# A change to a kernel

A Trainium2 kernel in raw Bass. Each change is traced through the code before it is run; then its result is given, and at the end why.

## The inputs

The reference program's inputs, by name, type and shape:

~~~text
x: float32 [8, 128, 128]
ctx_768: float32 [8, 128, 96]
mask_BxS_bf1: bool [8, 128]
mask_BxS2_bf1: bool [8, 128]
mask_BxS2_bk0: bool [8, 128]
L0_attn_Wq: float32 [128, 1024]
L0_attn_Wk: float32 [128, 1024]
L0_attn_Wv: float32 [128, 1024]
L0_attn_Wo: float32 [1024, 128]
L0_xattn_Wq: float32 [128, 512]
L0_xattn_Wk: float32 [96, 512]
L0_xattn_Wv: float32 [96, 512]
L0_xattn_Wout: float32 [512, 128]
L0_xattn_bout: float32 [128]
L0_ffn_router_w: float32 [8, 128]
L0_ffn_w1: float32 [8, 128, 512]
L0_ffn_b1: float32 [8, 512]
L0_ffn_w2: float32 [8, 512, 128]
L0_ffn_b2: float32 [8, 128]
L1_attn_Wq: float32 [16, 128, 64]
L1_attn_Wk: float32 [16, 128, 64]
L1_attn_Wv: float32 [16, 128, 64]
L1_attn_proj_w: float32 [128, 1024]
L1_attn_proj_b: float32 [128]
L1_xattn_Wq: float32 [128, 128]
L1_xattn_Wk: float32 [96, 128]
L1_xattn_Wv: float32 [96, 128]
L1_xattn_W_film_in: float32 [128, 256]
L1_xattn_b_film_in: float32 [256]
L1_xattn_W_film_out: float32 [128, 256]
L1_xattn_b_film_out: float32 [256]
L1_xattn_g_norm_in: float32 [128]
L1_xattn_b_norm_in: float32 [128]
L1_xattn_g_norm_out: float32 [128]
L1_xattn_b_norm_out: float32 [128]
L1_xattn_g_ffn: float32 [128]
L1_xattn_b_ffn: float32 [128]
L1_xattn_W1: float32 [128, 512]
L1_xattn_b1: float32 [512]
L1_xattn_W2: float32 [512, 128]
L1_xattn_b2: float32 [128]
L1_xattn_log_dt: float32 [128]
L1_xattn_A_re: float32 [128, 64]
L1_xattn_A_im: float32 [128, 64]
L1_xattn_C_re: float32 [128, 64]
L1_xattn_C_im: float32 [128, 64]
L1_xattn_D_skip: float32 [128]
L1_xattn_mod_gate: float32 []
L1_ffn_wqkv: float32 [2, 128, 1536]
L1_ffn_q_scale: float32 [2, 64]
L1_ffn_k_scale: float32 [2, 64]
L1_ffn_wo: float32 [2, 512, 128]
L1_ffn_ln_g: float32 [2, 128]
L1_ffn_ln_b: float32 [2, 128]
L1_ffn_w1: float32 [2, 128, 682]
L1_ffn_b1: float32 [2, 682]
L1_ffn_w2: float32 [2, 341, 128]
L1_ffn_b2: float32 [2, 128]
L2_attn_Wq: float32 [128, 128]
L2_attn_bq: float32 [128]
L2_attn_Wk: float32 [128, 128]
L2_attn_bk: float32 [128]
L2_attn_Wv: float32 [128, 128]
L2_attn_bv: float32 [128]
L2_attn_Wo: float32 [128, 128]
L2_attn_bo: float32 [128]
L2_attn_rel_k_emb: float32 [257, 8]
L2_attn_rel_v_emb: float32 [257, 8]
L2_xattn_Wq: float32 [128, 128]
L2_xattn_Wk: float32 [96, 128]
L2_xattn_Wv: float32 [96, 128]
L2_xattn_Wo: float32 [128, 128]
L2_ffn_gate_w: float32 [128, 8]
L2_ffn_w1: float32 [8, 128, 512]
L2_ffn_w2: float32 [8, 512, 128]
L3_attn_Wq_down: float32 [128, 1024]
L3_attn_Wk_down: float32 [128, 1024]
L3_attn_Wv_down: float32 [128, 1024]
L3_attn_Wq_up_c: float32 [64, 4]
L3_attn_Wq_up_e: float32 [64, 4]
L3_attn_Wk_up_c: float32 [64, 4]
L3_attn_Wk_up_e: float32 [64, 4]
L3_attn_Wv_up: float32 [64, 8]
L3_attn_Wc: float32 [128, 128]
L3_xattn_ln_x_g: float32 [96]
L3_xattn_ln_x_b: float32 [96]
L3_xattn_ln_l_g: float32 [128]
L3_xattn_ln_l_b: float32 [128]
L3_xattn_qn_g: float32 [64]
L3_xattn_kn_g: float32 [64]
L3_xattn_Wq: float32 [128, 128]
L3_xattn_Wkv: float32 [256, 96]
L3_xattn_Wlkv: float32 [256, 128]
L3_xattn_Wo: float32 [128, 128]
L3_xattn_bo: float32 [128]
L3_ffn_w_g: float32 [128, 8]
L3_ffn_c_fc: float32 [8, 128, 512]
L3_ffn_c_proj: float32 [8, 512, 128]
~~~

## The kernel

This version passes the check below. Parts that the changes do not touch are left out, as marked.

~~~python
import itertools
from contextlib import ExitStack
import numpy as np
import concourse.bass as bass
from concourse import mybir
LAYERS = (0, 1, 2, 3, 4, 5, 6, 7, 8, 9, 10, 11)
ALU = mybir.AluOpType
ACT = mybir.ActivationFunctionType
F32 = mybir.dt.float32
BF16 = mybir.dt.bfloat16
AX_X = mybir.AxisListType.X
ds = bass.ds
P = 128
B = 8
PAIRS = B // 2
D = 128
CTX = 96
BANK = 512
# ... lines 19 to 21 left out
    def __init__(self, sem, names, base=0):
        self.sem, self.names, self.now, self.base = sem, list(names), 0, base
        self.last_turn, self.left_out = None, []
        assert len(set(self.names)) == len(self.names)
    def leave_out(self, turn, names):
        self.last_turn, self.left_out = turn, [n for n in names if n in self.names]
    def turn(self):
        return len(self.names)
# ... lines 30 to 42 left out
    def at(self, name, it=0):
        place = self.names.index(name)
        if isinstance(it, int) and it == self.last_turn:
            place -= sum(n in self.left_out for n in self.names[:place])
        return (it + 1) * len(self.names) + (self.base + place + 1)
class Core:
    def __init__(self, nc, ctx):
        self.nc, self.ctx, self.counts = nc, ctx, {}
        self.ln_sem = {n: self.sem(f"ln_{n}") for n in ("dve", "pool", "pe", "act")}
        self.ln_passed = dict.fromkeys(self.ln_sem, 0)
    def sbuf(self, name, shape, dt=F32):
        return self.ctx.enter_context(self.nc.sbuf_tensor(name, shape, dt))
    def sem(self, name):
        return self.ctx.enter_context(self.nc.semaphore(name))
    def marks(self, name, names):
        return Marks(self.sem(name), names)
    def count(self, name):
        if name not in self.counts:
            self.counts[name] = Count(self.sem(name))
        self.counts[name].base = self.counts[name].raised
        return self.counts[name]
    def loop_marks(self, name, names, loops):
        count = self.count(name)
# ... lines 66 to 74 left out
    def load_table(self, func):
        self.nc.scalar.activation(self.unused[:, :], self.ones[:, 0:1], func)
# ... lines 77 to 81 left out
    def __init__(self, tensor):
        self.tensor, self.at = tensor, 0
    def take(self, *shape):
        n = int(np.prod(shape))
        ap = self.tensor[:, self.at:self.at + n]
        self.at += n
        assert self.at <= self.tensor.shape[1], self.at
        if len(shape) == 2:
            ap = ap.rearrange("p (a b) -> p a b", a=shape[0])
        if len(shape) == 3:
            ap = ap.rearrange("p (a b c) -> p a b c", a=shape[0], b=shape[1])
        return ap
def for_heads(bias, n=4):
    return bias.unsqueeze(1).broadcast_to([bias.shape[0], n, bias.shape[1]])
def layer_l0_xattn(core, tag, w):
    nc, ps, norm = core.nc, core.ps, NormInBlock(core)
    H, K = 8, 64
    CH = H * K // P
# ... lines 100 to 105 left out
    shift, prob = c.take(2, BANK), c.take(H, P)
# ... lines 107 to 110 left out
    half = lambda h: slice(h * BANK, h * BANK + BANK)
    (ones_set, x_out, biased, filled, emptied, scores, tops, shifted, turned, exped, valued, inverse, normed, added) = (
        core.count(n) for n in (
            "ones_set", "x_out", "x_biased", "bank_filled", "bank_emptied", "attn_scores", "attn_tops", "attn_shifted",
            "attn_turned", "attn_exped", "attn_valued", "attn_inverse", "attn_normed", "attn_added"))
    TURNS = range(-1, B + 2)
    first = [("k", 0, i) for i in range(CH)] + [("v", 0), ("q", 0, 0), ("q", 0, 1)]
# ... lines 118 to 126 left out
    with nc.Block(tag, no_gpsimd_drain=True) as block:
# ... lines 128 to 288 left out
class Count:
    def __init__(self, sem):
        self.sem, self.raised, self.base = sem, 0, 0
    def up(self, by=1):
        self.raised += by
        return by
    def at(self, n, by=1):
        return self.base + (n + 1) * by
class NormInBlock:
    EVENTS = ("stats", "aggr", "eps", "rstd", "xn", "turned")
    def __init__(self, core, src=None, out=None, earlier=None):
        self.core, self.nc = core, core.nc
        self.src, self.out = core.x if src is None else src, core.xn if out is None else out
        self.halves = 0 if earlier is None else earlier.halves + 2
        counts = [core.count(f"norm_{n}") for n in self.EVENTS] if earlier is None else earlier.counts
        self.counts = counts
        self.stats, self.aggr, self.eps, self.rstd, self.xn, self.turned = counts
    def batch(self, count, b):
        return count.at(self.halves * (B // 2) + b)
    def half(self, count, h):
        return count.at(self.halves + h)
    def dve_stats(self, dve, h):
        nc, core, half = self.nc, self.core, B // 2
# ... lines 312 to 321 left out
        core, half = self.core, B // 2
# ... lines 323 to 327 left out
    def dve(self, dve):
        for h in range(2):
            self.dve_stats(dve, h)
        for h in range(2):
            self.dve_xn(dve, h)
    def pool(self, pool, h):
        core, half = self.core, B // 2
        pool.wait_ge(self.eps.sem, self.half(self.eps, h))
        rows = slice(half * h, half * h + half)
        self.nc.gpsimd.tensor_tensor(core.ln_rstd[:, rows], core.ln_ve[:, rows], core.ln_half[:, rows], ALU.pow) \
            .then_inc(self.rstd.sem, self.rstd.up())
    def pe(self, pe, h, bank):
        for b in range(B // 2 * h, B // 2 * (h + 1)):
            pe.wait_ge(self.xn.sem, self.batch(self.xn, b))
            t = self.nc.tensor.transpose(self.core.ps[bank][:, b % 4 * P:(b % 4 + 1) * P], self.out[:, b, :],
                                         self.core.ident[:, :])
        t.then_inc(self.turned.sem, self.turned.up())
class SmallHeads:
    STEPS = 2 * B
    EVENTS = ("scores", "tops", "shifted", "turned", "exped", "valued", "outs", "back", "inverse", "normed",
              "turned_out", "outT", "projected", "added")
    def __init__(self, core, c, wo, more=None, o=None):
        self.core, self.nc, self.wo = core, core.nc, wo
# ... lines 351 to 356 left out
        self.prob = self.take_prob(c)
# ... lines 358 to 488 left out
    def act(self, act, scale):
        for p in range(self.STEPS + 3):
            if p < self.STEPS:
                self.act_exp(act, p, scale)
            if p % 2 == 0 and 0 <= (p - 4) // 2 < B:
                self.act_outT(act, (p - 4) // 2, 7)
            if p % 2 == 0 and 0 <= (p - 2) // 2 < B:
                self.act_outs(act, (p - 2) // 2)
def layer_l2_xattn(core, tag, w):
    nc, ps, norm = core.nc, core.ps, NormInBlock(core)
# ... lines 499 to 502 left out
    ones_set, keys_made, values_made, keys_out, keys_read, keys_out1, values_out, x_out, queries_made, queries_out = (
        core.count(n) for n in ("ones_set", "keys_made", "values_made", "keys_out", "keys_read",
                                                "keys_out1", "values_out", "x_out", "queries_made", "queries_out"))
    half = lambda h: slice(h * BANK, h * BANK + BANK)
    made = lambda bank: ps[bank][:, :].rearrange("p (b h d) -> p b h d", b=4, h=16)
    with nc.Block(tag, no_gpsimd_drain=True) as block:
        @block.gpsimd
        def _(pool):
            nc.gpsimd.memset(sm.vaug[:, :, :, 8:9], 1.0).then_inc(ones_set.sem, ones_set.up())
            for h in range(2):
                norm.pool(pool, h)
            pool.wait_ge(keys_read.sem, keys_read.at(0))
            for i in range(4):
                nc.gpsimd.tensor_scalar(sm.km[:, i, half(1)], keys, of_four[:, i:i + 1], None, ALU.mult) \
                    .then_inc(keys_out1.sem, keys_out1.up())
# ... lines 518 to 576 left out
def layer_l3_attn(core, tag, w):
    nc, ps, norm = core.nc, core.ps, NormInBlock(core)
    c = Carve(core.scratch)
    down = [w.take(8, P) for _ in range(3)]
# ... lines 581 to 586 left out
    (ones_set, eff_made, eff_out, x_out, made, rotated, k_summed, q_summed, keys_out, values_made, values_out) = (
        core.count(n) for n in ("ones_set", "eff_made", "eff_out", "x_out", "made", "rotated",
                                                "k_summed", "q_summed", "keys_out", "values_made", "values_out"))
    half = lambda h: slice(h * BANK, h * BANK + BANK)
    ORDER = (("k", eff_k[:, 0, :]), ("ks", eff_k[:, 1, :]), ("q", eff_q[:, 0, :]), ("qs", eff_q[:, 1, :]))
    with nc.Block(tag, no_gpsimd_drain=True) as block:
# ... lines 593 to 683 left out
class Link:
    def __init__(self, eng, chain):
        self.eng, self.chain, self.n = eng, chain, 0
    def __call__(self, *instructions):
        for ins in instructions:
            ins.then_inc(self.chain.sem, self.chain.up())
            self.n += 1
        self.eng.wait_ge(self.chain.sem, self.chain.at(self.n - 1))
def unit(m, name, n, it, units):
    return m.at(f"{name}{n % units}", it if n >= 0 else it - 1)
class Route:
    BANK_OF_SCORES = 7
    def __init__(self, core, tag, c, w):
        self.core, self.nc, self.tag = core, core.nc, tag
        self.wr, self.tri = w.take(8), w.take(P)
        self.gates, self.val, self.prob = c.take(8, B), c.take(B, 8), c.take(B, 8)
        self.spare, self.top, self.col, self.total = c.take(B, 16), c.take(B, 8), c.take(B), c.take(B)
        self.picks, self.before = [c.take(B, 8) for _ in range(2)], [c.take(B, 8) for _ in range(2)]
        self.chain, self.scored, self.shifted, self.exped, self.picked, self.counted, self.done = (
            core.count(f"route_{n}") for n in ("chain", "logits", "shifted", "exp", "picks", "counts", "by_token"))
    def scores(self, n=0):
        at = 64 * n
        return self.core.ps[self.BANK_OF_SCORES][:, at:at + 64]
    def by_batch(self, ap):
        return ap.rearrange("p (b e) -> p b e", e=8)
    def pe(self, pe):
        for b in range(B):
            mm = self.nc.tensor.matmul(self.scores()[:, b * 8:(b + 1) * 8], self.core.xnT[:, b * P:(b + 1) * P], self.wr,
                                       start=True, stop=True)
        mm.then_inc(self.scored.sem, self.scored.up())
    def pe_counts(self, pe):
        pass
    def act(self, act):
        act.wait_ge(self.shifted.sem, self.shifted.at(0))
        self.nc.scalar.activation(self.prob, self.prob, ACT.Exp).then_inc(self.exped.sem, self.exped.up())
    def dve_shift(self, dve, link):
        nc, scores = self.nc, self.by_batch(self.scores())
# ... lines 721 to 724 left out
    def dve(self, dve):
        nc, prob, pick = self.nc, self.prob, self.picks[0]
        link = Link(dve, self.chain)
        self.dve_shift(dve, link)
        dve.wait_ge(self.exped.sem, self.exped.at(0))
        link(nc.vector.tensor_reduce(self.col, prob, AX_X, ALU.add))
        link(nc.vector.reciprocal(self.col, self.col))
        link(nc.vector.tensor_tensor(prob, prob, over_experts(self.col), ALU.mult))
        pick_top(nc, link, prob, self.spare, self.top, pick, 2, -1.0)
        link(nc.vector.tensor_tensor(pick, pick, prob, ALU.mult))
        link(nc.vector.tensor_tensor(self.total, self.top[:, :, 0], self.top[:, :, 1], ALU.add))
# ... lines 736 to 744 stand in the diff
            self.nc.tensor.matmul(self.scores(k), self.tri, self.picks[k].rearrange("p b e -> p (b e)"),
                                  start=True, stop=False)
            mm = self.nc.tensor.matmul(self.scores(k), self.core.ones[:, :],
# ... lines 748 to 765 stand in the diff
            link(nc.vector.tensor_tensor(before[0][:, b, :], before[0][:, b - 1, :], first[:, b - 1, :], ALU.add))
        link(nc.vector.tensor_tensor(before[1][:, 0, :], before[0][:, B - 1, :], first[:, B - 1, :], ALU.add))
        for b in range(1, B):
            v = nc.vector.tensor_tensor(before[1][:, b, :], before[1][:, b - 1, :], second[:, b - 1, :], ALU.add)
# ... lines 770 to 782 stand in the diff
    E, HC = 8, 4
    UNITS, COUNTS_AT, ASIDE_AT = 2 * E, 2, 4
    UP_BANKS, Y_BANKS = (0, 1, 2, 3), (4, 5, 6)
    wa, wb = [c.take(HC * P) for _ in range(2)], [c.take(HC, D) for _ in range(2)]
    hT = [c.take(HC, BANK) for _ in range(2)]
    half = lambda h: slice(h * BANK, h * BANK + BANK)
    x_out, up_made, up_out, down_made, added = (core.count(n) for n in (
        "x_out", "expert_up", "expert_act", "expert_down", "expert_added"))
    loads = [core.count(f"expert_weights{s}") for s in range(2)]
    with nc.Block(tag, no_gpsimd_drain=True) as block:
        @block.sync
        def _(sp):
            for e in range(E):
                if e >= 2:
                    sp.wait_ge(down_made.sem, down_made.at(2 * (e - 2) + 1))
                load = loads[e % 2]
                sp.dma_start(wa[e % 2], w1[e]).then_inc(load.sem, load.up(16))
                sp.dma_start(wb[e % 2].rearrange("p c d -> p (c d)"), w2[e]).then_inc(load.sem, load.up(16))
        @block.gpsimd
        def _(pool):
            for h in range(2):
                norm.pool(pool, h)
            if other is not None:
                pool.wait_ge(norm.xn.sem, norm.batch(norm.xn, B - 1))
                for h in range(2):
                    other.pool(pool, h)
        @block.tensor
        def _(pe):
            def up(u):
                e, h = u // 2, u % 2
                if h == 0:
                    pe.wait_ge(loads[e % 2].sem, loads[e % 2].at(e // 2, 32))
                for i in range(HC):
                    if u > 0:
                        pe.wait_ge(up_out.sem, up_out.at((u - 1) * HC + i))
                    nc.tensor.matmul(ps[UP_BANKS[i]][:, :], wa[e % 2][:, i * P:(i + 1) * P], core.xnT[:, half(h)],
                                     start=True, stop=True).then_inc(up_made.sem, up_made.up())
            def down(u):
                e, h = u // 2, u % 2
                pe.wait_ge(up_out.sem, up_out.at(u * HC + HC - 1))
                if u >= 3:
                    pe.wait_ge(added.sem, added.at(u - 3))
                for t in range(4):
                    for i in range(HC):
                        mm = nc.tensor.matmul(ps[Y_BANKS[u % 3]][:, t * P:(t + 1) * P], hT[h][:, i, t * P:(t + 1) * P],
# ... lines 828 to 856 left out
        def _(dve):
# ... lines 858 to 863 left out
            for u in range(UNITS):
# ... lines 865 to 867 left out
                if u >= 2:
                    dve.wait_ge(added.sem, added.at(u - 2))
# ... lines 870 to 874 left out
                v.then_inc(added.sem, added.up())
def pe_logits(core, pe, tag, wr, done):
    pe.wait_ge(*core.w_loaded[tag])
    for b in range(B):
        mm = core.nc.tensor.matmul(core.ps[0][:, b * 8:(b + 1) * 8], core.xnT[:, b * P:(b + 1) * P], wr,
                                   start=True, stop=True)
    mm.then_inc(done.sem, done.up())
def over_experts(col):
    return col.unsqueeze(2).broadcast_to([P, B, 8])
def dve_softmax(core, dve, link, prob, col, logits_done, shifted, exp_done, done):
# ... lines 885 to 888 left out
    nc.vector.tensor_tensor(prob, logits, over_experts(col), ALU.subtract).then_inc(shifted.sem, shifted.up())
# ... lines 890 to 892 left out
    nc.vector.tensor_tensor(prob, prob, over_experts(col), ALU.mult).then_inc(done.sem, done.up())
    dve.wait_ge(done.sem, done.at(0))
# ... lines 895 to 899 left out
    link(m)
    link(nc.vector.memset(top[:, :, k:8], low))
    for b in range(B):
        m = nc.vector.match_replace(spare[:, b, :], top[:, b, :], spare[:, b, :], low)
    link(m)
    link(nc.vector.tensor_tensor(out, values, spare[:, :, 0:8], ALU.not_equal))
def layer_l2_ffn(core, tag, w, w1, w2):
    c = Carve(core.scratch)
# ... lines 908 to 915 stand in the diff
    CAP = int(P * 2.0 / E) + 1
    N = B * CAP
    PARTS = ((0, 3), (3, 6), (6, 8))
    c = Carve(core.scratch)
    wr, b1, b2, tri, order = w.take(E), w.take(E, HC), w.take(E), w.take(P), w.take(CAP)
    placed, scored = w.take(B, E, CAP), w.take(B, E, CAP)
    given = [w.take(B, P)[0:CAP * (last - first)] for first, last in PARTS]
    wa, wb = c.take(E, HC * P), c.take(E, HC, D)
    taken, yT = c.take(E, B, CAP), c.take(B, E, CAP)
    hT = [c.take(HC, N) for _ in range(2)]
    y = c.take(B, D)
    prob, col, mask, place = c.take(B, E), c.take(B), c.take(B, E), c.take(B, E)
    own, left, top = c.take(P)[0:64, :], c.take(P)[0:64, :], c.take(8)[0:64, :]
    UP_BANKS, DOWN_BANKS, TURN_BANK, OUT_BANKS = (0, 1, 2), (3, 4), 5, (6, 7)
    half = lambda h: slice(h * BANK, h * BANK + BANK)
    flat = lambda ap: ap.rearrange("p a b -> p (a b)")
    (chain, logits_done, shifted, exp_done, ready, turned, chosen, back, masked, counted, x_out, weights_loaded, found,
     weighed, gathered, copied, up, gelu, down, down_out, filled, emptied, spread, added) = (
        core.count(n) for n in (
            "route_chain", "route_logits", "route_shifted", "route_exp", "route_by_token", "route_by_expert",
            "route_chosen", "route_gates", "route_picks", "route_counts", "x_out", "rows_loaded", "attn_tops",
            "attn_shifted", "attn_scores", "qk_out", "attn_projected", "attn_exped", "attn_valued", "attn_outs",
            "bank_filled", "bank_emptied", "attn_turned", "attn_added"))
    turns = [("given", k, h) for k in range(3) for h in range(2)] + [("out", k, h) for k in range(3) for h in range(2)]
    at = {1: {0: turns[0], 1: turns[1]}, 2: {0: turns[2], 1: turns[3]}, 3: {0: turns[4], 1: turns[5]},
          5: {0: turns[6], 1: turns[7]}, 7: {0: turns[8], 1: turns[9]}, 9: {0: turns[10], 1: turns[11]}}
    spread_at = {6: 0, 8: 1, 10: 2}
    with nc.Block(tag, no_gpsimd_drain=True) as block:
        @block.sync
        def _(sp):
            for n in range(2):
                four = slice(4 * n, 4 * n + 4)
                sp.dma_start(wa[:, four, :], w1[four].rearrange("e p f -> p e f")) \
                    .then_inc(weights_loaded.sem, weights_loaded.up(16))
                sp.dma_start(wb[:, four].rearrange("p e c d -> p e (c d)"), w2[four].rearrange("e p f -> p e f")) \
                    .then_inc(weights_loaded.sem, weights_loaded.up(16))
        @block.gpsimd
        def _(pool):
            for h in range(2):
                norm.pool(pool, h)
            pool.wait_ge(weighed.sem, weighed.at(3))
            conv_kernels(core, pool, 2)
        @block.tensor
        def _(pe):
# ... lines 960 to 981 left out
            def turn(task):
                kind, k, h = task
# ... lines 984 to 986 left out
                first, last = PARTS[k]
# ... lines 988 to 1047 left out
        def _(dve):
# ... lines 1049 to 1067 left out
            spots = [a.rearrange("p b e c -> p (b e) c") for a in (placed, scored)]
# ... lines 1069 to 1078 left out
            def empty(task):
                kind, k, h = task
# ... lines 1081 to 1102 left out
def layer_l0_attn(core, tag, w):
    nc, ps, norm = core.nc, core.ps, NormInBlock(core)
    CH, K = 8, 64
    c = Carve(core.scratch)
    wqT, wo, wk, wvT = w.take(CH, P), w.take(CH, D), w.take(CH * P), w.take(CH, P)
    both = c.take(2 * CH, D)
    ek, ekT, us, gg, mm = c.take(CH, P), c.take(CH * P), c.take(CH * P), c.take(CH, D), c.take(D)
    top, tot, inv = c.take(2, CH), c.take(2, CH), c.take(2, CH)
    K_BANKS, T_BANKS, U_BANKS, G_BANKS = (0, 1), (2, 3), (4, 5), (6, 7)
    half = lambda h: slice(h * BANK, h * BANK + BANK)
# ... lines 1113 to 1115 left out
     sums_act, heads_made, inverse, scaled, joined, joined_out, projected, added) = (
        core.count(n) for n in (
            "x_out", "keys_out1", "keys_out", "keys_made", "attn_tops", "attn_exped", "attn_turned", "qk_out",
            "exped_left", "queries_made", "queries_out", "attn_shifted", "attn_scores", "attn_inverse", "attn_normed",
            "attn_valued", "attn_outs", "attn_projected", "attn_added"))
    with nc.Block(tag, no_gpsimd_drain=True) as block:
        @block.gpsimd
        def _(pool):
            for h in range(2):
                norm.pool(pool, h)
            conv_kernels(core, pool, 0)
# ... lines 1127 to 1265 left out
def layer_l1_attn(core, tag, w):
    nc, ps, norm = core.nc, core.ps, NormInBlock(core)
    H, K, UNITS, STEPS = 16, 64, B // 2, 2 * B
# ... lines 1269 to 1275 left out
    shift, prob = c.take(2, BANK), c.take(8, P)
# ... lines 1277 to 1280 left out
    tokens = lambda ap: ap.rearrange("p (b t) -> p b t", b=2)
    rows = lambda n: slice(K * n, K * n + K)
    half = lambda h: slice(h * BANK, h * BANK + BANK)
    (ones_set, x_out, filled, emptied, stored, loaded0, loaded1, scores, tops, shifted, turned, exped, valued, inverse,
     normed, added) = (
        core.count(n) for n in (
            "ones_set", "x_out", "bank_filled", "bank_emptied", "v_stored", "v_loaded0", "v_loaded1",
            "attn_scores", "attn_tops", "attn_shifted", "attn_turned", "attn_exped", "attn_valued", "attn_inverse",
            "attn_normed", "attn_added"))
# ... lines 1290 to 1302 left out
    with nc.Block(tag, no_gpsimd_drain=True) as block:
# ... lines 1304 to 1329 left out
        def _(pe):
# ... lines 1331 to 1336 left out
            def project(u, m):
# ... lines 1338 to 1342 left out
                else:
                    weight, first = (wq, 4 * (m - 4)) if m < 8 else (wk, 4 * (m - 8))
# ... lines 1345 to 1353 left out
            for n in TURNS:
# ... lines 1355 to 1363 left out
                if 0 <= n + 1 < STEPS:
                    u, first = (n + 1) // 4, (n + 1) % 4 * 4
# ... lines 1366 to 1494 left out
    def __init__(self, core, out):
        super().__init__(core, out=out)
        self.first, self.chained = core.count("norm_first"), core.count("chained")
    def pool(self, pool, h):
        core, tt, rows = self.core, self.nc.gpsimd.tensor_tensor, slice(B // 2 * h, B // 2 * (h + 1))
# ... lines 1500 to 1502 left out
        link = Link(pool, self.chained)
# ... lines 1504 to 1509 left out
def layer_l3_xattn(core, tag, w):
    nc, ps = core.nc, core.ps
    H, K, STEPS = 2, 64, B // 2
# ... lines 1513 to 1521 left out
    shift, prob = c.take(2, BANK), c.take(8, P).rearrange("p (h n) t -> p h n t", h=2)
# ... lines 1523 to 1997 left out
def layer_l1_ffn(core, tag, w):
    nc, ps = core.nc, core.ps
    DEPTH, HID, H, K, HF = 2, 341, 8, 64, D // 2
    WIDTHS = [P, P, HID - 2 * P]
    CHUNKS = len(WIDTHS)
# ... lines 2003 to 2005 left out
    GATED_BANKS, DOWN_BANK = (((0, 1), (2, 3), (0, 1)), ((2, 3), (6, 7), (2, 3))), (5, 1)
# ... lines 2007 to 2207 left out
            def down(d, h):
                pe.wait_ge(gated.sem, gated.at(chunk_at(d, h, CHUNKS - 1)))
                for t in range(4):
                    for i, m in enumerate(WIDTHS):
                        mm = nc.tensor.matmul(ps[DOWN_BANK[h]][:, t * P:(t + 1) * P], hT[h][0:m, i, t * P:(t + 1) * P],
                                              w2[d][0:m, i, :], start=(i == 0), stop=(i == CHUNKS - 1))
                mm.then_inc(down_made.sem, down_made.up())
# ... lines 2215 to 2391 left out
            def add(d, g):
                dve.wait_ge(projected.sem, projected.at(g))
                if d > 0:
                    dve.wait_ge(joined.sem, joined.at(2 * (d - 1) + g % 8 // 4))
                nc.vector.tensor_tensor(res[:, g % 8, :], res[:, g % 8, :], ps[O_BANKS[1]][:, Y_AT:Y_AT + D], ALU.add) \
                    .then_inc(added.sem, added.up())
# ... lines 2398 to 2492 left out
SSM = 64
TAPS = 16
SEGMENTS = P // TAPS
# ... lines 2496 to 2527 left out
def conv_kernels(core, pool, part):
    nc, s = core.nc, core.ssm
    N, R, S = SSM, TAPS, SEGMENTS
# ... lines 2531 to 2534 left out
    wa = c.take(S, 2 * N)
# ... lines 2536 to 2582 left out
class StateSpace:
    def __init__(self, core):
# ... lines 2585 to 2594 left out
def top_attention(core, tag, c, spare, toe, wq, wk, wv, film, film_bias, gate, g_in, b_in, u, scale_out, shift_out):
    nc, ps, norm = core.nc, core.ps, NormInBlock(core)
    H, K, TOP = 4, 32, 32
# ... lines 2598 to 2621 left out
        def _(sp):
            sp.dma_start(core.conv_dram.ap(), core.conv_kp).then_inc(taps.sem, 16)
            sp.wait_ge(taps.sem, taps.base + 16)
            CHN = 16
            for n in range(D // CHN):
                src = bass.AP(tensor=core.conv_dram.ap().tensor, offset=n * CHN * 2 * P,
                              ap=[[1, P], [2 * P, CHN], [1, P]])
                sp.dma_start(toe[:, n * CHN:(n + 1) * CHN, :], src).then_inc(rows.sem, 16)
# ... lines 2630 to 2836 left out
def state_space_out(core, tag, c, toe, u, scale_out, shift_out, w1, w2, b1, b2, gf, bf, g_out, b_out):
    nc, ps = core.nc, core.ps
    GROUPS, HC = D // 16, 4
    mid = NormInBlock(core, c.take(B, D), core.xn)
    y = mid.src
    last = NormInBlock(core, u, core.xn, earlier=mid)
    turns = c.take(2 * 4, P)
    hT = [toe[:, 16 * n:16 * n + 16, :].rearrange("p (i a) t -> p i (a t)", i=HC) for n in range(2)]
# ... lines 2845 to 2851 left out
    with nc.Block(tag, no_gpsimd_drain=True) as block:
# ... lines 2853 to 2922 left out
        def _(dve):
# ... lines 2924 to 2938 left out
            for h in range(2):
# ... lines 2940 to 2942 left out
                nc.vector.tensor_tensor(part, part, ps[4 + h][:, :], ALU.add).then_inc(summed.sem, summed.up())
                dve.wait_ge(summed.sem, summed.at(h))
# ... lines 2945 to 2947 left out
                dve.wait_ge(last.xn.sem, last.batch(last.xn, B // 2 * h + B // 2 - 1))
# ... lines 2949 to 2951 left out
                nc.vector.tensor_tensor(core.x[:, in_half(h), :], core.x[:, in_half(h), :], part, ALU.add) \
                    .then_inc(added.sem, added.up())
def layer_l1_xattn(core, tag, w):
# ... lines 2955 to 2957 left out
    w1, w2, b1, b2, gf, bf = w.take(4 * P), w.take(4, D), w.take(4), w.take(D), w.take(1), w.take(1)
# ... lines 2959 to 2965 left out
def wide(*parts):
    out = []
    for a in parts:
        a = np.asarray(a)
        a = a.reshape(a.shape[0], -1)
        out.append(np.pad(a, ((0, P - a.shape[0]), (0, 0))))
    return np.ascontiguousarray(np.concatenate(out, 1))
def rows(a):
    a = np.asarray(a)
    return a.reshape(-1, P, a.shape[-1]).transpose(1, 0, 2).reshape(P, -1)
def lay_weights(i):
    g = {k: np.asarray(v) for k, v in i.items()}
    every = lambda a: np.broadcast_to(a[None], (P, a.shape[0]))
    lay = {}
    lay["l0_xattn"] = wide(g["L0_xattn_Wq"], g["L0_xattn_Wk"], g["L0_xattn_Wv"],
                           rows(g["L0_xattn_Wout"]), every(g["L0_xattn_bout"]))
    of_four = (np.arange(P)[:, None] % 32 // 8 == np.arange(4)[None, :]).astype(np.float32)
# ... lines 2983 to 2989 stand in the diff
    heads = lambda a: a.transpose(1, 0, 2).reshape(D, 16 * 64)
    proj = g["L1_attn_proj_w"].T.reshape(16, 64, D).transpose(1, 0, 2)
    lay["l1_attn"] = wide(*[heads(g[f"L1_attn_W{n}"]) for n in "qkv"], np.concatenate([proj, proj]),
                          g["L1_attn_proj_b"][:, None])
    twice = lambda a: np.concatenate([a, a])[:, None]
    lkv = g["L3_xattn_Wlkv"].T
    lay["l3_xattn"] = wide(g["L3_xattn_Wq"].T, lkv, g["L3_xattn_Wkv"].T, g["L3_xattn_Wo"].T, every(g["L3_xattn_bo"]),
                           *[g[f"L3_xattn_ln_{n}"][:, None] for n in ("x_g", "x_b", "l_g", "l_b")],
                           twice(g["L3_xattn_qn_g"]), twice(g["L3_xattn_kn_g"]))
    parts = [*xpos_tables(), np.eye(P, k=1, dtype=np.float32)]
# ... lines 3000 to 3019 left out
    placed = np.where(of_four > 0, g[n + "bq"][:, None], 0).astype(np.float32)
# ... lines 3021 to 3060 left out
def build(nc, x_in, ctx_in, ctxk_in, masks_in, text_in, ssm_in, out, weights, experts):
    names = [LAYER_NAMES[n] for n in LAYERS]
    with ExitStack() as ctx:
# ... lines 3064 to 3078 left out
        core.scratch = core.sbuf("scratch", [P, SCRATCH])
        wbuf = [core.sbuf(f"weights{n}", [P, WEIGHTS]) for n in range(2)]
        core.conv_kp = core.sbuf("conv_kernels_sb", [P, 2 * P])[:, :]
        core.ssm = StateSpace(core)
        core.unused = core.sbuf("unused", [P, 1])
        core.ln_half = core.sbuf("ln_half", [P, B])
        core.ident_bf, core.causal_bf = core.sbuf("ident_bf", [P, P], BF16), core.sbuf("causal_bf", [P, P], BF16)
        core.band_bf = core.sbuf("band_bf", [P, P], BF16)
        core.ones_bf = core.sbuf("ones_bf", [P, P], BF16)
        core.key_bias, core.lat_key_bias = core.sbuf("key_bias", [P, B * P], BF16), core.sbuf("lat_bias", [P, B, 2 * P], BF16)
        core.ps = [ctx.enter_context(nc.psum_tensor(f"bank{n}", [P, BANK], F32)) for n in range(8)]
# ... lines 3090 to 3101 stand in the diff
            eng.dma_start(wbuf[n % 2][:, 0:width], weights[name]).then_inc(buffer_loaded[n % 2], 16)
        with nc.Block("start", no_gpsimd_drain=True) as block:
            @block.sync
            def _(sp):
                sp.dma_start(core.ssm.inputs, ssm_in).then_inc(core.ssm.loaded, 16)
                sp.dma_start(wbuf[0][:, 0:FIRST], weights[names[0]][:, 0:FIRST]).then_inc(core.first_loaded, 16)
                sp.dma_start(core.x[:, :, :], x_in.rearrange("b s d -> s b d")).then_inc(core.x_loaded, 16)
                sp.dma_start(wbuf[0][:, FIRST:first_width], weights[names[0]][:, FIRST:]).then_inc(buffer_loaded[0], 16)
                sp.dma_start(core.ctxT[:CTX, :], ctx_in).then_inc(core.inputs_loaded, 16)
                sp.dma_start(core.mask_bytes[:, :], masks_in.broadcast_to([P, 2 * B * P])) \
# ... lines 3112 to 3117 stand in the diff
            @block.vector
            def _(dve):
# ... lines 3120 to 3125 stand in the diff
                nc.gpsimd.memset(core.ident_bf[:, :], 0.0).then_inc(constants, 1)
                nc.gpsimd.memset(core.causal_bf[:, :], 0.0).then_inc(constants, 1)
                nc.gpsimd.memset(core.band_bf[:, :], 0.0).then_inc(constants, 1)
                pool.wait_ge(constants, 3)
                nc.gpsimd.affine_select(out=core.ident_bf[:, :], in_=core.ident_bf[:, :], compare_op=ALU.not_equal,
                                        fill=1.0, base=0, pattern=[[-1, P]], channel_multiplier=1)
                nc.gpsimd.affine_select(out=core.causal_bf[:, :], in_=core.causal_bf[:, :], compare_op=ALU.is_ge,
                                        fill=-FAR, base=0, pattern=[[-1, P]], channel_multiplier=1)
                nc.gpsimd.affine_select(out=core.band_bf[:, :], in_=core.band_bf[:, :], compare_op=ALU.is_ge,
                                        fill=-FAR, base=0, pattern=[[-1, P]], channel_multiplier=1) \
                    .then_inc(constants, 1)
                pool.wait_ge(constants, 4)
                nc.gpsimd.affine_select(out=core.band_bf[:, :], in_=core.band_bf[:, :], compare_op=ALU.is_ge,
                                        fill=-FAR, base=64, pattern=[[1, P]], channel_multiplier=-1)
                nc.gpsimd.memset(core.ident[:, :], 0.0).then_inc(prepared, 1)
# ... lines 3141 to 3153 left out
        with nc.Block("finish", no_gpsimd_drain=True) as block:
            @block.sync
            def _(sp):
                sp.dma_start(out.rearrange("b s d -> s b d"), core.x[:, :, :]).then_inc(stored, 16)
                sp.wait_ge(stored, 16)
# ... lines 3159 to 3163 left out
def kernel(**inputs):
# ... lines 3165 to 3175 left out
    lay = lay_weights(g)
# ... lines 3177 to 3189 left out
~~~

## The check

Each version is built for the chip and then run in the instruction-level simulator with its race detector on. The run must end, and the outputs must be finite and agree with the reference within bounds. A version can fail by a data race, a semaphore race, a deadlock, NaN or inf, wrong values, a read of memory that it has not written, or a refusal by the build. The simulator fills memory that was never written with NaN and refuses most reads of bytes that still belong to an earlier tile.

## Change 1, to the kernel above

~~~diff
--- before.py
+++ after.py
@@ -736,9 +736,21 @@
         link(nc.vector.reciprocal(self.total, self.total))
         nc.vector.tensor_tensor(self.gates.rearrange("p e b -> p b e"), pick, over_experts(self.total), ALU.mult) \
             .then_inc(self.done.sem, self.done.up())
-class RouteWithCapacity(Route):
+class RouteToPlaces(Route):
     CAP = int(2 * 1.25 * B * P // 8)
     CAP += CAP % 2
+    FIRST, LAST = 2, 7
+    ROWS = (LAST - FIRST) * CAP
+    def __init__(self, core, tag, c, w):
+        super().__init__(core, tag, c, w)
+        n = self.LAST - self.FIRST
+        self.first_row, self.unread = w.take(2 * B, n), w.take(2 * B)
+        self.both = c.take(2 * B, 8)
+        self.picks = [self.both[:, B * k:B * k + B, :] for k in range(2)]
+        self.spots, self.row, self.given = c.take(2 * B, n), c.take(2 * B), c.take(2 * B)
+        self.placed, self.sourced = core.count("route_chosen"), core.count("route_gates")
+    def by_choice(self, ap):
+        return ap.rearrange("p (k e) -> p k e", e=8)
     def pe_counts(self, pe):
         pe.wait_ge(self.picked.sem, self.picked.at(0))
         for k in range(2):
@@ -748,18 +760,14 @@
                                        self.before[k].rearrange("p b e -> p (b e)"), start=False, stop=True)
         mm.then_inc(self.counted.sem, self.counted.up())
     def dve(self, dve):
-        nc, val, prob, before = self.nc, self.val, self.prob, self.before
+        nc, val, prob, before, both = self.nc, self.val, self.prob, self.before, self.both
         first, second = self.picks
-        link = Link(dve, self.chain)
+        some = slice(self.FIRST, self.LAST)
+        link = self.link = Link(dve, self.chain)
         self.dve_shift(dve, link)
         link(nc.vector.tensor_copy(val, self.by_batch(self.scores())))
         pick_top(nc, link, val, self.spare, self.top, second, 2, -3.0e38)
         pick_top(nc, link, val, self.spare, self.top, first, 1, -3.0e38)
-        dve.wait_ge(self.exped.sem, self.exped.at(0))
-        link(nc.vector.tensor_tensor(prob, prob, second, ALU.mult))
-        link(nc.vector.tensor_reduce(self.total, prob, AX_X, ALU.add))
-        link(nc.vector.reciprocal(self.total, self.total))
-        link(nc.vector.tensor_tensor(prob, prob, over_experts(self.total), ALU.mult))
         link(nc.vector.tensor_tensor(second, second, first, ALU.subtract))
         link(nc.vector.memset(before[0][:, 0, :], 0.0))
         for b in range(1, B):
@@ -770,13 +778,33 @@
             if b < B - 1:
                 link(v)
         v.then_inc(self.picked.sem, self.picked.up())
+        dve.wait_ge(self.exped.sem, self.exped.at(0))
+        link(nc.vector.tensor_tensor(val, first, second, ALU.add))
+        link(nc.vector.tensor_tensor(prob, prob, val, ALU.mult))
+        link(nc.vector.tensor_reduce(self.total, prob, AX_X, ALU.add))
+        link(nc.vector.reciprocal(self.total, self.total))
+        link(nc.vector.tensor_tensor(prob, prob, over_experts(self.total), ALU.mult))
         dve.wait_ge(self.counted.sem, self.counted.at(0))
+        counts = self.by_choice(self.core.ps[self.BANK_OF_SCORES][:, 0:2 * B * 8])
+        link(nc.vector.scalar_tensor_tensor(out=both, in0=counts, scalar=self.CAP + 0.5, in1=both, op0=ALU.is_lt,
+                                            op1=ALU.mult))
+        link(nc.vector.tensor_tensor(self.spots, counts[:, :, some], self.first_row, ALU.add))
+        link(nc.vector.tensor_tensor(self.spots, self.spots, both[:, :, some], ALU.mult))
+        link(nc.vector.tensor_reduce(self.row, self.spots, AX_X, ALU.add))
+        link(nc.vector.tensor_tensor(self.row, self.row, self.unread, ALU.add))
+        nc.vector.tensor_copy(self.core.places[:, :], self.row).then_inc(self.placed.sem, self.placed.up())
+        link(nc.vector.tensor_tensor(val, first, second, ALU.add))
+        nc.vector.tensor_tensor(self.gates.rearrange("p e b -> p b e"), val, prob, ALU.mult) \
+            .then_inc(self.done.sem, self.done.up())
+    def dve_sources(self, dve):
+        nc, both = self.nc, self.both
+        some = slice(self.FIRST, self.LAST)
+        link = self.link
+        link(nc.vector.tensor_scalar(self.core.sources[:, :], self.row, self.ROWS - 1.0, None, ALU.min))
         for k in range(2):
-            link(nc.vector.scalar_tensor_tensor(out=self.picks[k], in0=self.by_batch(self.scores(k)),
-                                                scalar=self.CAP + 0.5, in1=self.picks[k], op0=ALU.is_lt, op1=ALU.mult))
-        link(nc.vector.tensor_tensor(first, first, second, ALU.add))
-        nc.vector.tensor_tensor(self.gates.rearrange("p e b -> p b e"), first, prob, ALU.mult) \
-            .then_inc(self.done.sem, self.done.up())
+            link(nc.vector.tensor_tensor(self.spots[:, B * k:B * k + B, :], self.picks[k][:, :, some],
+                                         self.prob[:, :, some], ALU.mult))
+        nc.vector.tensor_reduce(self.given, self.spots, AX_X, ALU.add).then_inc(self.sourced.sem, self.sourced.up())
 def mixture(core, tag, c, w1, w2, act_func, route, aside=None):
     nc, ps, x, norm = core.nc, core.ps, core.x, NormInBlock(core)
     other = None if aside is None else NormInBlock(core, aside, aside, earlier=norm)
@@ -908,8 +936,202 @@
     mixture(core, tag, c, w1, w2, ACT.Gelu_apprx_tanh, Route(core, tag, c, w),
             aside=core.ctxk)
 def layer_l3_ffn(core, tag, w, w1, w2):
+    nc, ps, x, norm = core.nc, core.ps, core.x, NormInBlock(core)
+    E, HC = 8, 4
     c = Carve(core.scratch)
-    mixture(core, tag, c, w1, w2, ACT.Gelu, RouteWithCapacity(core, tag, c, w))
+    route = RouteToPlaces(core, tag, c, w)
+    CAP, FIRST, LAST, ROWS = route.CAP, route.FIRST, route.LAST, route.ROWS
+    TILES = -(-ROWS // P)
+    dense = lambda experts: [(e, h) for e in experts for h in range(2)]
+    jobs = dense(range(FIRST)) + [(e, None) for e in range(FIRST, LAST)] + dense(range(LAST, E))
+    A, Z = 2 * FIRST, 2 * FIRST + LAST - FIRST
+    COUNTS_AT = 1
+    UP_BANKS, Y_BANKS, TURN_BANK = (0, 1, 2, 3), (4, 5, 6), 7
+    wa, wb = c.take(E, HC * P), c.take(E, HC, D)
+    hT = [c.take(HC, BANK) for _ in range(2)]
+    taken, takenT = c.take(TILES, D), c.take(TILES * P)
+    made, back = [c.take(3, D) for _ in range(2)], c.take(2 * B, D)
+    half = lambda h: slice(h * BANK, h * BANK + BANK)
+    flat = lambda ap: ap.rearrange("p a b -> p (a b)")
+    groups = [slice(g, min(g + 4, TILES)) for g in range(0, TILES, 4)]
+    x_out, up_made, up_out, down_made, added, filled, emptied = (core.count(n) for n in (
+        "x_out", "expert_up", "expert_act", "expert_down", "expert_added", "bank_filled", "bank_emptied"))
+    loads = [core.count(f"expert_weights{n}") for n in range(2)] + [core.count("rows_loaded")]
+    load_of = lambda e: loads[min(e, 2)]
+    put, stored = core.count("rows_put"), core.count("rows_stored")
+    fetched = [core.count(f"rows_fetched{g}") for g in range(4)]
+    returned = [core.count(f"rows_returned{g}") for g in range(4)]
+    N = lambda j: BANK if jobs[j][1] is not None else CAP
+    with nc.Block(tag, no_gpsimd_drain=True) as block:
+        @block.sync
+        def _(sp):
+            for e in range(2):
+                sp.dma_start(wa[:, e, :], w1[e]).then_inc(loads[e].sem, loads[e].up(16))
+                sp.dma_start(flat(wb[:, e]), w2[e]).then_inc(loads[e].sem, loads[e].up(16))
+            for rest in (slice(2, 5), slice(5, 8)):
+                sp.dma_start(wa[:, rest, :], w1[rest].rearrange("e p f -> p e f")) \
+                    .then_inc(loads[2].sem, loads[2].up(16))
+                sp.dma_start(wb[:, rest].rearrange("p e c d -> p e (c d)"), w2[rest].rearrange("e p f -> p e f")) \
+                    .then_inc(loads[2].sem, loads[2].up(16))
+            sp.wait_ge(put.sem, put.at(2 * B - 1, 16))
+            for g, tiles in enumerate(groups):
+                sp.dma_start(taken[:, tiles, :], core.taken_dram[tiles.start * P:tiles.stop * P, :]
+                             .rearrange("(t p) d -> p t d", p=P)).then_inc(fetched[g].sem, fetched[g].up(16))
+            for j in range(A, Z):
+                s = j - A
+                sp.wait_ge(added.sem, added.at(j))
+                sp.dma_start(core.made_dram[s * CAP:s * CAP + 2 * P, :].rearrange("(t p) d -> p t d", p=P),
+                             made[s % 2][:, 0:2, :]).then_inc(stored.sem, stored.up(16))
+                sp.dma_start(core.made_dram[s * CAP + 2 * P:s * CAP + CAP, :], made[s % 2][0:CAP - 2 * P, 2, :]) \
+                    .then_inc(stored.sem, stored.up(16))
+        @block.gpsimd
+        def _(pool):
+            for h in range(2):
+                norm.pool(pool, h)
+            pool.wait_ge(core.taken_cleared, 16)
+            pool.wait_ge(norm.xn.sem, norm.batch(norm.xn, B - 1))
+            pool.wait_ge(route.placed.sem, route.placed.at(0))
+            for b in range(B):
+                for k in range(2):
+                    n = B * k + b
+                    nc.gpsimd.indirect_dma_start(core.taken_dram, bass.IndirectOffsetOnAxis(core.places[:, n:n + 1], 0),
+                                                 core.xn[:, b, :], None).then_inc(put.sem, put.up(16))
+            pool.wait_ge(route.sourced.sem, route.sourced.at(0))
+            pool.wait_ge(stored.sem, stored.at(2 * (LAST - FIRST) - 1, 16))
+            for b in range(B):
+                for k in range(2):
+                    n = B * k + b
+                    nc.gpsimd.indirect_dma_start(back[:, n, :], None, core.made_dram,
+                                                 bass.IndirectOffsetOnAxis(core.sources[:, n:n + 1], 0)) \
+                        .then_inc(returned[b // 2].sem, returned[b // 2].up(16))
+        @block.tensor
+        def _(pe):
+            def up(j):
+                e, h = jobs[j]
+                pe.wait_ge(load_of(e).sem, load_of(e).at(0, 32) if e < 2 else load_of(e).at(0, 64))
+                tokens = takenT[:, (e - FIRST) * CAP:(e - FIRST) * CAP + CAP] if h is None else core.xnT[:, half(h)]
+                for i in range(HC):
+                    if j > 0:
+                        pe.wait_ge(up_out.sem, up_out.at((j - 1) * HC + i))
+                    nc.tensor.matmul(ps[UP_BANKS[i]][:, 0:N(j)], wa[:, e, i * P:(i + 1) * P], tokens,
+                                     start=True, stop=True).then_inc(up_made.sem, up_made.up())
+            def down(j):
+                e, h = jobs[j]
+                pe.wait_ge(up_out.sem, up_out.at(j * HC + HC - 1))
+                if j >= 3:
+                    pe.wait_ge(added.sem, added.at(j - 3))
+                for t in range(0, N(j), P):
+                    n = min(P, N(j) - t)
+                    for i in range(HC):
+                        mm = nc.tensor.matmul(ps[Y_BANKS[j % 3]][0:n, t:t + P], hT[j % 2][:, i, t:t + n], wb[:, e, i, :],
+                                              start=(i == 0), stop=(i == HC - 1))
+                mm.then_inc(down_made.sem, down_made.up())
+            def turn(g):
+                pe.wait_ge(fetched[g].sem, fetched[g].at(0, 16))
+                if g == 0:
+                    pe.wait_ge(route.done.sem, route.done.at(0))
+                else:
+                    pe.wait_ge(emptied.sem, emptied.at(g - 1))
+                for t in range(groups[g].start, groups[g].stop):
+                    m = nc.tensor.transpose(ps[TURN_BANK][:, t % 4 * P:(t % 4 + 1) * P], taken[:, t, :], core.ident[:, :])
+                m.then_inc(filled.sem, filled.up())
+            for h in range(2):
+                norm.pe(pe, h, Y_BANKS[h])
+            pe.wait_ge(*core.w_loaded[tag])
+            pe.wait_ge(x_out.sem, x_out.at(1))
+            route.pe(pe)
+            for j in range(A):
+                up(j)
+                if j == COUNTS_AT:
+                    route.pe_counts(pe)
+                if j > 0:
+                    down(j - 1)
+            down(A - 1)
+            turn(0)
+            for j in range(A, len(jobs) + 1):
+                if j < Z:
+                    pe.wait_ge(emptied.sem, emptied.at(min(j - A, 3)))
+                if j < len(jobs):
+                    up(j)
+                if j - A < 3:
+                    turn(j - A + 1)
+                if j > A:
+                    down(j - 1)
+        @block.scalar
+        def _(act):
+            core.load_table(ACT.Exp)
+            act.wait_ge(norm.turned.sem, norm.half(norm.turned, 0))
+            nc.scalar.copy(core.xnT[:, half(0)], ps[Y_BANKS[0]][:, :]).then_inc(x_out.sem, x_out.up())
+            route.act(act)
+            core.load_table(ACT.Gelu)
+            for j in range(len(jobs)):
+                if j >= 2:
+                    act.wait_ge(down_made.sem, down_made.at(j - 2))
+                for i in range(HC):
+                    act.wait_ge(up_made.sem, up_made.at(j * HC + i))
+                    nc.scalar.activation(hT[j % 2][:, i, 0:N(j)], ps[UP_BANKS[i]][:, 0:N(j)], ACT.Gelu) \
+                        .then_inc(up_out.sem, up_out.up())
+        @block.vector
+        def _(dve):
+            def add(j):
+                e, h = jobs[j]
+                dve.wait_ge(down_made.sem, down_made.at(j))
+                bank = ps[Y_BANKS[j % 3]]
+                if h is None:
+                    s = j - A
+                    if s >= 2:
+                        dve.wait_ge(stored.sem, stored.at(2 * (s - 2) + 1, 16))
+                    n = CAP - 2 * P
+                    nc.vector.tensor_copy(flat(made[s % 2][:, 0:2, :]), bank[:, 0:2 * P])
+                    v = nc.vector.tensor_copy(made[s % 2][0:n, 2, :], bank[0:n, 2 * P:3 * P])
+                else:
+                    if j >= 2 and jobs[j - 2][1] is not None:
+                        dve.wait_ge(added.sem, added.at(j - 2))
+                    for t in range(4):
+                        b = 4 * h + t
+                        v = nc.vector.scalar_tensor_tensor(
+                            out=x[:, b, :], in0=bank[:, t * P:(t + 1) * P], scalar=route.gates[:, e, b:b + 1],
+                            in1=x[:, b, :], op0=ALU.mult, op1=ALU.add)
+                v.then_inc(added.sem, added.up())
+            def empty(g):
+                dve.wait_ge(filled.sem, filled.at(g))
+                n = (groups[g].stop - groups[g].start) * P
+                nc.vector.tensor_copy(takenT[:, 4 * P * g:4 * P * g + n], ps[TURN_BANK][:, 0:n]) \
+                    .then_inc(emptied.sem, emptied.up())
+            def take_back(g):
+                dve.wait_ge(returned[g].sem, returned[g].at(0, 64))
+                for k in range(2):
+                    if k == 1:
+                        dve.wait_ge(summed.sem, summed.at(g))
+                    for b in (2 * g, 2 * g + 1):
+                        n = B * k + b
+                        v = nc.vector.scalar_tensor_tensor(out=x[:, b, :], in0=back[:, n, :],
+                                                           scalar=route.given[:, n:n + 1], in1=x[:, b, :],
+                                                           op0=ALU.mult, op1=ALU.add)
+                    if k == 0:
+                        v.then_inc(summed.sem, summed.up())
+            summed = core.count("rows_summed")
+            norm.dve(dve)
+            dve.wait_ge(norm.turned.sem, norm.half(norm.turned, 1))
+            dve.wait_ge(x_out.sem, x_out.at(0))
+            nc.vector.tensor_copy(core.xnT[:, half(1)], ps[Y_BANKS[1]][:, :]).then_inc(x_out.sem, x_out.up())
+            route.dve(dve)
+            dve.wait_ge(route.done.sem, route.done.at(0))
+            for j in range(A):
+                add(j)
+            route.dve_sources(dve)
+            for g in range(3):
+                empty(g)
+            for j in range(A, Z):
+                add(j)
+                if j == A:
+                    empty(3)
+            for j in range(Z, len(jobs)):
+                add(j)
+            dve.wait_ge(added.sem, added.at(len(jobs) - 1))
+            dve.wait_ge(route.sourced.sem, route.sourced.at(0))
+            for g in range(4):
+                take_back(g)
 def layer_l0_ffn(core, tag, w, w1, w2):
     nc, ps, norm = core.nc, core.ps, NormInBlock(core)
     E, HC = 8, 4
@@ -2983,7 +3205,10 @@
     lay["l2_xattn"] = wide(*[g[f"L2_xattn_W{n}"] for n in "qkvo"], of_four)
     lay["l2_ffn"] = wide(g["L2_ffn_gate_w"])
     tri = np.triu(np.ones((P, P), np.float32))
-    lay["l3_ffn"] = wide(g["L3_ffn_w_g"], tri)
+    cap, first, last = RouteToPlaces.CAP, RouteToPlaces.FIRST, RouteToPlaces.LAST
+    unread = RouteToPlaces.ROWS + np.arange(2 * B)[None, :] * P + np.arange(P)[:, None]
+    first_row = (np.arange(last - first) * cap - 1)[None, None, :] - unread[:, :, None]
+    lay["l3_ffn"] = wide(g["L3_ffn_w_g"], tri, first_row.astype(np.float32), unread.astype(np.float32))
     lay["l0_ffn"] = wide(g["L0_ffn_router_w"].T, g["L0_ffn_b1"].reshape(8, 4, P).transpose(2, 0, 1),
                          g["L0_ffn_b2"].T, tri, np.broadcast_to(np.arange(1, 34, dtype=np.float32), (P, 33)))
     lay["l0_attn"] = wide(rows(g["L0_attn_Wq"].T), rows(g["L0_attn_Wo"]), g["L0_attn_Wk"], rows(g["L0_attn_Wv"].T))
@@ -3090,12 +3315,18 @@
         buffer_loaded = [core.sem(f"weights{n}_loaded") for n in range(2)]
         core.w_loaded = {name: (buffer_loaded[n % 2], 16 * (n // 2 + 1)) for n, name in enumerate(names)}
         core.conv_dram = nc.dram_tensor("conv_kernels", (P, 2 * P), F32, kind="Internal")
+        core.taken_dram = nc.dram_tensor("rows_of_tokens", (RouteToPlaces.ROWS + 2 * B * P, D), F32, kind="Internal").ap()
+        core.made_dram = nc.dram_tensor("rows_of_experts", (RouteToPlaces.ROWS, D), F32, kind="Internal").ap()
+        core.places = core.sbuf("places", [P, 2 * B], mybir.dt.uint32)
+        core.sources = core.sbuf("sources", [P, 2 * B], mybir.dt.uint32)
+        core.zeros = core.sbuf("zeros", [P, D])
+        core.taken_cleared = core.sem("rows_cleared")
         core.v_dram = nc.dram_tensor("values", (2, P, 16 * 64), F32, kind="Internal")
         core.first_loaded, core.x_loaded, core.inputs_loaded = (
             core.sem(n) for n in ("first_weights_loaded", "x_loaded", "inputs_loaded"))
         prepared, stored = core.sem("constants_ready"), core.sem("out_stored")
         FIRST, first_width = 2 * 8 * P, weights[names[0]].shape[1]
-        constants = core.sem("bf_constants_cleared")
+        constants, zeros_made = core.sem("bf_constants_cleared"), core.sem("zeros_made")
         def load_weights(eng, n):
             name = names[n]
             width = weights[name].shape[1]
@@ -3112,6 +3343,10 @@
                     .then_inc(core.inputs_loaded, 16)
                 sp.dma_start(core.text_bytes[:, :], text_in).then_inc(core.inputs_loaded, 16)
                 sp.dma_start(core.ctxk[:, :, :], ctxk_in.rearrange("b s d -> s b d")).then_inc(core.inputs_loaded, 16)
+                sp.wait_ge(zeros_made, 1)
+                n = -(-RouteToPlaces.ROWS // P)
+                sp.dma_start(core.taken_dram[0:n * P, :].rearrange("(t p) d -> p t d", p=P),
+                             core.zeros[:, :].unsqueeze(1).broadcast_to([P, n, D])).then_inc(core.taken_cleared, 16)
             @block.scalar
             def _(act):
                 conv_angles_act(core, act)
@@ -3120,6 +3355,7 @@
                 conv_angles_dve(core, dve)
             @block.gpsimd
             def _(pool):
+                nc.gpsimd.memset(core.zeros[:, :], 0.0).then_inc(zeros_made, 1)
                 nc.gpsimd.memset(core.ln_half[:, :], -0.5)
                 nc.gpsimd.memset(core.ones_bf[:, :], 1.0)
                 nc.gpsimd.memset(core.lat_key_bias[:, :, P:], 0.0)
~~~

### Trace

1. The diff in order.
 - `RouteToPlaces`: CAP, ROWS; new `both`, `spots`, `row`, `given`, `places`, `sources`.
 - Its `dve`: softmax work moved after `picked`; counts read from bank 7 in one piece; `placed` and `done` raised. `dve_sources` is new and raises `sourced`.
 - `layer_l3_ffn`: own block with loads, row scatter, fetch, transposes, experts, stores, gathers. Banks 0-7; semaphores `rows_put`, `rows_stored`, four `rows_fetched`, four `rows_returned`, `rows_summed`.
 - `lay_weights`: `first_row` and `unread` appended.
 - `build`: two DRAM tensors, three SBUF tensors, `rows_cleared`, `zeros_made`.
 - Start block: Pool clears `zeros`, SP clears the head of `taken_dram`.

2. Numbers. `CAP = int(2*1.25*8*128//8)` is 320, already even. ROWS = 1600, TILES = 13. `groups` are tiles 0-3, 4-7, 8-11 and 12. A = 4, Z = 9, and there are 13 jobs.

3. Do the indices stay in bounds and unique? A kept choice gives (count + s*320 - 1 - unread) + unread, so s*320 + count - 1, with count at most 320: rows 0..1599. A dropped choice gives 1600 + n*128 + p, at most 3647, inside 3648 rows. All values are exact in fp32. Every destination differs, so the Trainium skill's warning about repeated indices in an indirect scatter does not bite.

4. Are all fetched bytes written? SP reads 13*128 = 1664 rows. The clear writes rows 0..1663 after `zeros_made`. Pool waits `core.taken_cleared, 16` before scattering, and SP waits `put.at(15, 16)` = base+256, all sixteen scatters, before fetching. `sources` is min(row, 1599); the five slots store 256+64 rows each, covering 0..1599. Pool waits `stored.at(9, 16)` = base+160, every store, before gathering. These reads close.

5. Routing on DVE. `counts` covers bank 7 columns 0:128, which are `scores(0)` and `scores(1)`. One PSUM input with an SBUF `in1` is legal. PE enters the counts only after `picked`, which follows the linked copy of the logits. `both` is rewritten after `counted`, when PE has read the picks. `row`, `places` and `gates` follow linked producers. `sourced` is raised by the last reduction, after linked `sources`; Pool waits it. This closes.

6. Could the transposes hit counts still being read? `turn(0)` waits `route.done`, raised after the linked bank-7 read. Later turns wait `emptied.at(g - 1)`, and `empty(g)` waits `filled.at(g)`. Bank 7 closes.

7. Columns used by routed jobs: j=4 reads 0:320 after group 0; j=5 reads 320:640 after `emptied.at(1)`; j=6 reads 640:960 after `at(2)`; j=7 reads 960:1280 after `at(3)`; j=8 reads 1280:1600 after `at(3)`. All lie inside emptied groups.

8. Can that order deadlock? DVE runs `empty(0..2)` before `add(4)`. PE runs turn(0), up(4), turn(1), then up(5), turn(2), down(4). `empty(2)` needs turn(2), issued before down(4), and of DVE down(4) only needs `added.at(1)`. At j=6 PE waits `emptied.at(2)`, runs up(6), turn(3), down(5); ACT for job 6 needs `down_made.at(4)`, already issued. DVE then does add(4), empty(3), and j=7 proceeds. The last trip, j=13, skips up and runs down(12), waiting `added.at(9)`. No cycle.

9. Y banks: `down(j)` uses bank 4 + j%3 and waits `added.at(j - 3)`. Routed output is 128, 128, then 64 rows; DVE reads only 0:64 of the last. Accumulation groups run one after another, so each `start` clears bits only of finished groups. hT reuse is guarded by `down_made.at(j - 2)`. The first `down` uses of banks 4 and 5 wait for `x_out.at(1)`. Closed.

10. Residual `x`: job 9 skips its own wait since `jobs[7]` is routed. Is it ordered after job 2? DVE's waits on `stored` for slots 2-4 follow SP's waits on `added`, which are beyond job 2. `take_back` waits the last `added` and then `summed` between choices. Closed.

11. Reuse of `made`. SP, for slot s, waits `added.at(j)` and issues two stores from `made[s % 2]`, each adding 16 to the single `stored`. DVE for s >= 2 waits `stored.at(2 * (s - 2) + 1, 16)`. For s=2 that is base+32; s=3 base+64; s=4 base+96.

12. Which increments can meet base+32? DVE finishes job 4 (slot 0), SP issues stores 0 and 1. DVE finishes job 5 (slot 1), which takes no `stored` wait, and SP issues stores 2 and 3 with no wait for 0 and 1. Only then does DVE reach slot 2. So 64 units may be in flight while the wait asks for 32. The Trainium skill, under "Why a DMA increments its semaphore by 16 and not by 1", says two in-flight DMAs sharing a semaphore let such a wait pass before the earlier has landed. Its ordering section says completion is not FIFO per issuing engine, so the SP queue does not help.

13. Does any other line order them? PE, ACT and `added` never depend on `stored` before slot 2. Of `added`, `down(6)` waits for `added.at(3)` only. SP's next wait is `added.at(6)`, behind DVE's own wait. Nothing closes it. Units from stores 2 and 3 can stand in for 0 and 1, so DVE could overwrite `made[0]` while it is still read. The same shape repeats at s=3 and s=4. By contrast, `fetched` and `returned` have one semaphore per awaited group.

14. Space: the new carve is about 19,300 words per partition, but SCRATCH is not printed, nor the total semaphore use; no verdict rests on them.

15. Weighing: indices, coverage, banks and progress hold. The one open place is the partial wait on `stored` with later stores in flight. It is a semaphore ambiguity visible from structure, and the possible overwrite of `made` follows from it. The forecast is a semaphore race; the remaining doubt is whether the detector treats stores of one queue as ordered.

Verdict before the run: it fails with a semaphore race (chance of passing: 27 in 100).

### Result

The version failed with a semaphore race.

~~~text
SemaphoreRace: DVE (I-14834) waits for semaphore $228 rows_stored >= 32, which can be met by SP (I-14073) (incremented it to 16), SP (I-14074) (incremented it to 32) and also by SP (I-14076) (incremented it to 48), SP (I-14077) (incremented it to 64): on hardware the wait may pass after either.
~~~

## Trying a fix

Steps 11 and 12 found this: DVE's wait for `rows_stored >= 32` in slot 2 should count I-14073 and I-14074, but I-14076 and I-14077 can fill it. SP must let each slot's stores land before issuing the next; this needs no new semaphore and also mends slots 3 and 4.

~~~diff
--- before.py
+++ after.py
@@ -981,4 +981,6 @@
                 s = j - A
                 sp.wait_ge(added.sem, added.at(j))
+                if s > 0:
+                    sp.wait_ge(stored.sem, stored.at(2 * s - 1, 16))
                 sp.dma_start(core.made_dram[s * CAP:s * CAP + 2 * P, :].rearrange("(t p) d -> p t d", p=P),
                              made[s % 2][:, 0:2, :]).then_inc(stored.sem, stored.up(16))
~~~

SP now waits for base+32s before the stores of slot s. DVE's waits for 32, 64 and 96 therefore count only landed stores; later increments are ordered after the counted ones. Pool still waits for the full 160. SP waits only on stores already issued, so no cycle arises, and neither space nor the semaphore total grows. Job 9 still orders `x` through the `stored` waits. A hidden fault in the large new block is the main risk. Chance of passing: 85 in 100.

The patched version passed the check.

The patch cures the fault, at the price of the overlap between the stores of one slot and the next; a semaphore for each of the two `made` buffers would keep that overlap. Everything else of the change stays, and no other printed line needs the same mend. The simulator's check found no second fault; the patched version was not run on a chip.

## Why change 1 failed

The deciding rule comes from the Trainium skill on DMA and its semaphore: engines finish independently, and DMAs in flight on one semaphore let an intermediate wait pass early. A later increment is harmless once it is ordered after the wait, or after the increments that the wait counts.

Before the change these lines were not needed: `layer_l3_ffn` called `mixture`, whose printed `sync` block only loads weights and stores nothing from a rotating buffer.

On a chip DVE could overwrite `made[0]` while slot 0's store still reads it, putting wrong rows in `made_dram`. The skill supports that hazard; it was not run.

The trace in hindsight. Steps 11 and 12 decided it, with the right cause and the right wait. Step 2 is false: "there are 13 jobs"; `dense(range(LAST, E))` adds two, so 4 + 5 + 2 = 11. Step 8 is false where it builds on that: "The last trip, j=13" is j=11, which runs `down(10)` and waits `added.at(7)`, not `down(12)` and `added.at(9)`. Its deadlock finding still holds. The result settles step 15's doubt: the detector does not take stores of one SP queue as completing in order. The patched version keeps the `stored` waits that step 10 leans on, so the order on `x` stands. Step 3 is too wide where it says "A kept choice gives": that row holds only for experts 2 to 6, and a choice of expert 0, 1 or 7 takes its `unread` row whether kept or not. Its bounds and its uniqueness still hold. Step 14 left the space open, since SCRATCH is not printed.

To carry over. Where a rotating buffer is handed back by a partial count on one DMA semaphore, count every DMA that may already be issued to it before the wait; if later ones can fill the threshold, the wait does not prove the earlier ones finished.
